# A change to a kernel

A Trainium2 kernel in raw Bass. Each change is traced through the code before it is run; then its result is given, and at the end why.

## The inputs

From the reference program:

~~~python
kernel_name = 'mk_gnn_preln_d2_gnn_r16_b816f7'
~~~

The reference program's inputs, by name, type and shape:

~~~text
x: float32 [6250, 128]
src: int32 [206250]
dst: int32 [206250]
L0_gnn_W_enc: float32 [128, 128]
L0_gnn_b_enc: float32 [128]
L0_gnn_msg_W1: float32 [2, 128, 256]
L0_gnn_msg_b1: float32 [2, 128]
L0_gnn_msg_W2: float32 [2, 128, 128]
L0_gnn_msg_b2: float32 [2, 128]
L0_gnn_upd_W: float32 [2, 128, 256]
L0_gnn_upd_b: float32 [2, 128]
L0_gnn_ln_g: float32 [2, 128]
L0_gnn_ln_b: float32 [2, 128]
L0_gnn_W_out: float32 [128, 128]
L0_gnn_b_out: float32 [128]
L1_gnn_Wl: float32 [3, 128, 128]
L1_gnn_bl: float32 [3, 128]
L1_gnn_Wr: float32 [3, 128, 128]
~~~

## The kernel

This version passes the check below. Parts that the changes do not touch are left out, as marked.

~~~python
from contextlib import ExitStack
import concourse.bass as bass
from concourse import mybir
F32 = mybir.dt.float32
BF16 = mybir.dt.bfloat16
I32 = mybir.dt.int32
F32R = mybir.dt.float32r
ALU = mybir.AluOpType
ACT = mybir.ActivationFunctionType
AX = mybir.AxisListType.X
N = 6250
E = 206250
D = 128
P = 125
NT = N // P
ET = E // P
PAIRS = ET // 2
L0 = 2
L1 = 3
EPS = 1e-5
PARTS = 3
ROW = PARTS * D
W = D + 1
CELL = 128
GROUP = 4
PAIRED = NT // 2
BODY = 2 * NT // GROUP
# ... lines 28 to 40 left out
BOTH = 2 * COLS
# ... lines 42 to 44 left out
GW = 32
# ... lines 46 to 61 left out
ENC, MSG, UPD_H, UPD_M, OUT, LIN_L, LIN_R = 0, 1, 5, 7, 9, 10, 13
NW = 16
CONSTANTS = 31
B_1, B_UPD, B_OUT, B_LIN = 0, 2, 4, 5
NB = 8
# ... lines 67 to 75 stand in the diff
DUOS = NT // 2
PER = TB // 2
TURN, MULT, SPLIT, LOW, TABLE = PER + 1, PER + 2, PER + 3, PER + 4, 2 * PER + 3
class Steps:
    def __init__(self, eng, sem):
        self.eng, self.sem, self.base, self.k, self.i, self.per = eng, sem, 0, 0, None, 0
    def now(self):
        return self.base + self.k if self.i is None else self.i * self.per + (self.base + self.k)
    def did(self, ins):
        ins.then_inc(self.sem, 1)
        self.k += 1
        return self.now()
    def after(self, value):
        self.eng.wait_ge(self.sem, value)
    def last(self):
        self.after(self.now())
    def enter(self, i, per):
        self.base, self.k, self.i, self.per = self.base + self.k, 0, i, per
    def leave(self, times):
        assert self.k == self.per, (self.k, self.per)
        self.base, self.k, self.i = self.base + times * self.per, 0, None
def build(nc, x, src, dst, W_enc, b_enc, msg_W1, msg_b1, msg_W2, msg_b2, upd_W, upd_b, ln_g, ln_b,
          W_out, b_out, Wl, bl, Wr, out):
    with ExitStack() as ctx:
        def sb(name, shape, dt=F32):
            return ctx.enter_context(nc.sbuf_tensor(name, shape, dt))
        def sem(name):
            return ctx.enter_context(nc.semaphore(name))
        table_dram = [nc.dram_tensor(f"table_{n}", [N, ROW], BF16, kind="Internal").ap() for n in "ab"]
        sums_dram = [nc.dram_tensor(f"sums_{u}", [N + P, W], F32, kind="Internal").ap() for u in range(2)]
# ... lines 106 to 111 left out
        Hs = Hf[0:P, :].rearrange("p (t d) -> p t d", d=D)
        H = Hs[:, 1:NT + 1, :]
        AGGf = sb("AGGf", [128, (NT + 1) * W])
        AGGs = AGGf[0:P, :].rearrange("p (t d) -> p t d", d=W)
        AGG = AGGs[:, 1:NT + 1, :]
# ... lines 117 to 119 left out
        tabf = sb("tabf", [128, 2 * half])
        tabr = nc.alloc_sbuf_tensor_at("tabr", [128, NT * 2 * D], F32R, offset=tab_at)
        TABR = tabr[0:P, :].rearrange("p (t c d) -> p t c d", t=NT, c=2)
        TAB = tabf[0:P, :].bitcast(BF16).rearrange("p (n t c d) -> p n t c d", n=2, t=NT, c=PARTS)
# ... lines 124 to 129 stand in the diff
        wT = sb("wT", [D, NW, D])
        wM = sb("wM", [D, L0, D])
        bias = sb("bias", [P, NB, D])
# ... lines 133 to 136 left out
        ident = sb("ident", [128, 128])
        before = sb("before", [P, P])
# ... lines 139 to 143 left out
        std = sb("std", [P, NT])
        rstd = sb("rstd", [P, NT])
# ... lines 146 to 152 stand in the diff
        col1 = sb("col1", [128, 128], BF16)
        row1 = sb("row1", [128, 1])
# ... lines 155 to 170 left out
        arena_words = 11790
        STAGE_WORDS = PB * 2 * D * 4 + 4 * 128
        arena_at = (nc.sbuf_base + 31) // 32 * 32
        arena = sb("arena", [128, arena_words])
# ... lines 175 to 179 left out
        def carver(memory, words):
            at = [0]
            def carve(shape, dt=F32):
                n = 1
                for k in shape[1:]:
                    n *= k
                size = (n + 1) // 2 if dt == BF16 else n
                a = memory[0:shape[0], at[0]:at[0] + size]
                at[0] += size
                assert at[0] <= words, (at[0], words)
                if dt != F32:
                    a = a.bitcast(dt)[:, 0:n]
# ... lines 192 to 203 stand in the diff
        raws = carve([P, 3, 2, 2, D])
        rests = carve([P, 3, 2, 2, D])
        selfm = carve([P, 3, 2, D])
        carve = carver(arena, arena_words)
# ... lines 208 to 215 left out
        earlier = carve([P, 2, P])
# ... lines 217 to 219 left out
        part = carve([P, 2, 2, D])
        msum = carve([P, 2, W])
        msg = carve([P, 2, W])
        carve = carver(arena, arena_words)
# ... lines 224 to 230 left out
        carve = carver(arena[:, STAGE_WORDS:], arena_words - STAGE_WORDS)
# ... lines 232 to 234 left out
        carve = carver(tabf[:, half:2 * half], half)
        slist[1][1] = carve([128, 2, 4 * RG * CELL], BF16)
        stack_in = [carve([96, RG, D], BF16) for _ in range(2)]
        carve = carver(arena, arena_words)
# ... lines 239 to 242 left out
        carve = carver(Hf, NT * D)
# ... lines 244 to 246 left out
        carve = carver(AGGf, NT * W)
# ... lines 248 to 252 left out
        carve = carver(tabf[:, (NW + L0) * D:half], half - (NW + L0) * D)
        from_slots = carve([128, RG, NT, KS], BF16)
        ovint = carve([128, RG, NT], I32)
        carve = carver(Hf, NT * D)
        dstl = carve([P, ET], I32)
        samp = carve([P, NT])
        carve = carver(AGGf, NT * W)
        less = carve([P, NT, RG * (NT + 2)], BF16)
        carve = carver(arena, arena_words)
# ... lines 262 to 264 left out
        scale = carve([128, 2, BOTH])
# ... lines 266 to 301 left out
        psum = ctx.enter_context(nc.psum_tensor("psum", [128, 8, 512], F32))
        bank = [psum[:, k, :] for k in range(8)]
# ... lines 304 to 307 left out
        psT = [bank[0], bank[1]]
        psO = bank[2:2 + PB]
# ... lines 310 to 320 left out
        m_aTc = sem("aggregate_turned_copied")
# ... lines 322 to 324 left out
        m_zs = sem("update_summed")
# ... lines 326 to 329 left out
        m_h = sem("hidden_turned_copied")
# ... lines 331 to 333 left out
        m_self = sem("self_message_ready")
        m_hi = sem("halves_high_ready")
# ... lines 336 to 355 stand in the diff
        g_zero = sem("general_sums_cleared_and_tables_stored")
        g_idx = sem("general_indices_copied")
        g_rows = [[sem(f"general_rows_gathered{k}_{u}") for u in range(2)] for k in range(L0 + L1 - 1)]
# ... lines 359 to 365 left out
        g_add = [[sem(f"general_sums_added{k}_{u}") for u in range(2)] for k in range((L0 + L1 + 1) // 2)]
        g_back = sem("general_sums_loaded")
# ... lines 368 to 411 left out
        l_list = sem("linear_slots_loaded")
# ... lines 413 to 422 left out
        l_add = sem("linear_part_added")
        l_agg = sem("linear_aggregate_copied")
# ... lines 425 to 428 left out
        def rows_of_x(dram, sbuf):
            by_row = dram.rearrange("(t p) d -> p t d", p=P)
            return [(by_row[a:b], sbuf[a:b]) for a, b in ((0, WIDE), (WIDE, P))]
# ... lines 432 to 435 left out
        def hold(eng, name, s, value):
            eng.wait_ge(s, value)
            eng.sem_inc(gate[name], 1)
# ... lines 439 to 520 left out
        def sort_pe(pe, prepare_weights):
# ... lines 522 to 568 left out
            def turn(m, starting=False):
                pe.wait_ge(o_S, m * 2 + 2)
                if not starting:
                    pe.wait_ge(o_ST, m)
                for u in range(2):
                    t = pe.transpose(psTurn[0:TURNED, u * CELL // 2:(u + 1) * CELL // 2].bitcast(BF16), Sb[:, u].rearrange("p a k g -> p (a k g)"),
                                     ident_bf[:])
                pe.wait_ge(m_n, m + 1)
                for w in range(2):
                    t = pe.transpose(psTurn[:, 256 + w * D:256 + w * D + P], xn[:, w, :], ident[0:P, 0:P])
                t.then_inc(o_turn, 1)
# ... lines 580 to 683 left out
        def sort_dve(dve, input_step):
# ... lines 685 to 698 left out
            def find_cells(m, v, tiles):
# ... lines 700 to 703 left out
                fr, to = node[:, 0, :], node[:, 1, :]
# ... lines 705 to 772 left out
            def pick_and_find(m, n, v, w, tiles, starting):
                def product(u):
                    return step.did(dve.tensor_tensor(pairs(prod), pairs(one_cell[:, u]),
                                                      pairs(ranks_bf[:, u].rearrange("p g (k c) -> p (g k) c", c=NT)), ALU.mult))
# ... lines 777 to 780 left out
                fr, to = node[:, 0, :], node[:, 1, :]
# ... lines 782 to 909 left out
        def before_it(i, k, pos, buffers, extra=0):
            at = pos % BODY
            last = at - buffers if at >= buffers else max(q for q in range(BODY) if q % buffers == at) - BODY
# ... lines 913 to 917 left out
        def part_sums(u, p, width):
            return psA[u][0:P, p * D:p * D + width].rearrange("p (o d) -> p o d", o=1)
# ... lines 920 to 935 left out
        def part_sums(u, p, width):
            return psA[u][0:P, p * D:p * D + width].rearrange("p (o d) -> p o d", o=1)
# ... lines 938 to 1047 left out
        def cells_pe(pe, l):
            for h in range(2):
                kk = 2 * l + h
                n, ks = VISIT[h], HALVES[h]
                def gather(i, pos):
# ... lines 1053 to 1061 left out
                    for g in range(RG):
                        for p in range(PARTS):
                            for j in range(RG):
                                q = j * GW
                                s = 4 * k + j
                                if s < NT:
                                    fr, rows = toN[:, b, g * CELL + q:g * CELL + q + GW], TAB[:, 0, s, p, :]
                                elif j == SPARE_J:
                                    fr, rows = ident_bf[:, g * GW:(g + 1) * GW], ovrows[:, p, :]
# ... lines 1071 to 1281 left out
        def counts_dve(dve, l):
            def onehots(i, pos):
# ... lines 1284 to 1287 left out
                for a, numbers in enumerate((col1, colg)):
                    o = dve.tensor_tensor(pairs(oneE[:, pos % RING, :, a, :]), columns(numbers, 126, GROUP),
                                          along(curS2[:, pos * GROUP:(pos + 1) * GROUP, a, :], 126), ALU.is_equal)
                o.then_inc(l_from, 1)
# ... lines 1292 to 1312 stand in the diff
                        widen(dve, dve.tensor_copy, i, l, q)
                        if q in (1, UNITS // 2 + 1):
                            far_onehots(i, q // (UNITS // 2))
                        if q == 3:
                            sums_kept(i, bass.ds(i * 2, 1), 1, -1)
# ... lines 1318 to 1324 stand in the diff
            with dve.Fori(0, PAIRED) as i:
                for pos in range(BODY):
# ... lines 1327 to 1330 left out
                    if pos == 4:
                        sums(i, bass.ds(i * 2, 1), 1, -1)
                    if pos == LAST[0] + 5:
                        sums(i, bass.ds(i * 2 + 1, 1), 0, LAST[0])
# ... lines 1335 to 1341 stand in the diff
                sp.wait_ge(m_low, (k + 1) * DUOS)
            else:
                sp.wait_ge(s_tab, (k - L0 + 1) * NB_LOOPS)
# ... lines 1345 to 1347 left out
            if k:
                sp.wait_ge(g_back, 32 * k)
            for u in range(2):
                sp.dma_start(sums_dram[u][0:N, :].rearrange("(t p) d -> p t d", p=P),
                             zrow[:].rearrange("p (o d) -> p o d", o=1).to_broadcast([P, NT, W])
                             ).then_inc(g_zero, 16)
            if k < L0:
                for n in range(2):
                    sp.dma_start(table_dram[n].rearrange("(t p) d -> p t d", p=P),
# ... lines 1357 to 1376 stand in the diff
            if k >= L0:
                hold(pool, "pool", h_rows, 32 * NB_LOOPS * (k + 1 - L0))
            hold(pool, "pool", g_zero, 32 * (k + 1 + min(k + 1, L0)))
            for u in range(2):
                pool.dma_start(sums_dram[u][N:N + P, :], zrow[:]).then_inc(g_add[k // 2][u], 16)
            tables = 2 if k < L0 else 1
            done = 2 * PAIRS * k + 2
            with pool.Fori(0, PAIRS) as i:
# ... lines 1385 to 1390 left out
                for u in range(2):
# ... lines 1392 to 1395 left out
                    for n in range(tables):
                        pool.indirect_dma_start(rows[:, u, n].rearrange("p c d -> p (c d)"), None, table_dram[n],
                                                bass.IndirectOffsetOnAxis(ap=(sidx, didx)[n][:, u:u + 1], axis=0)
                                                ).then_inc(rows_got(k)[u], 16)
                for u in range(2):
                    hold(pool, "pool", g_cp, i * 2 + (u + 1 + done))
# ... lines 1402 to 1431 stand in the diff
                for u in range(2):
                    pe.wait_ge(g_drep, i * 2 + (u - 1 + done))
                    pe.wait_ge(g_same, i * 2 + done)
                    pe.transpose(psD[u][0:P, 0:P], drep[:, u, :], ident[0:P, 0:P]).then_inc(g_dT, 1)
# ... lines 1436 to 1438 left out
                    pe.wait_ge(g_cp, i * 2 + done)
                    pe.matmul(psM[u][0:P, 0:W], same[:, u, :], msg[:, u, :], start=True, stop=True).then_inc(g_sum, 1)
# ... lines 1441 to 1462 stand in the diff
                for u in range(2):
                    act.wait_ge(g_sum, i * 2 + (u + 1 + done))
                    act.wait_ge(g_add[k // 2][u], i * 16 + added(k))
                    act.copy(msum[:, u, :], psM[u][0:P, 0:W]).then_inc(g_cp, 1)
# ... lines 1467 to 1479 left out
        def duo(q):
            return slice(2 * q, 2 * q + 2)
        def block_of(c):
            return slice(c * TB, (c + 1) * TB)
        def reused(eng, s, value):
            if value > 0:
                eng.wait_ge(s, value)
        def update_pe(pe, l, q):
            pe.wait_ge(m_aTc, l * DUOS + q + 1)
            reused(pe, m_zs, l * DUOS + q - 1)
            for w in range(2):
                to = psZ[q % 2][0:P, w * D:(w + 1) * D]
# ... lines 1492 to 1558 left out
        def first_act(act):
            act.wait_ge(o_move, 48 * RG)
            act.wait_ge(s_h, 1 + NB_LOOPS)
            for p in range(MULT, DUOS + LOW):
                split_act(act, 0, p)
        def std_act(act, c, n):
# ... lines 1565 to 1581 stand in the diff
                    reused(act, m_z, l * DUOS + q - 1)
                    act.copy(aT[:, q % 2, :, 0:P], psAT[q % 2][:, 0:2 * D].rearrange("k (w p) -> k w p", w=2)[:, :, 0:P]).then_inc(m_aTc, 1)
                if 0 <= p < DUOS and p % PER == PER - 1:
                    std_act(act, p // PER, norm_at(l, 0, p // PER))
                x = p - MULT
                if last and 0 <= x < DUOS and x % PER == PER - 1:
                    std_act(act, x // PER, norm_at(l, 1, x // PER))
                if 0 <= p - PER < DUOS:
                    q = p - PER
                    act.wait_ge(m_rs, norm_at(l, 0, q // PER) + 1)
# ... lines 1592 to 1595 left out
                if 0 <= p - TURN < DUOS:
                    q = p - TURN
                    act.wait_ge(m_nT, l * DUOS + q + 1)
                    act.activation(HT[:, duo(q), :], psNT[q % 2][:, 0:2 * D].rearrange("k (w p) -> k w p", w=2)[:, :, 0:P], ACT.Identity,
                                   bias=cols[:, C_B + l:C_B + l + 1], scale=cols[:, C_G + l:C_G + l + 1]).then_inc(m_h, 1)
# ... lines 1601 to 1603 left out
                if 0 <= p - TABLE < DUOS:
                    q = p - TABLE
# ... lines 1606 to 1618 stand in the diff
            order = sorted([(c * PER + PER - 1, 0, c) for c in range(NB_LOOPS)] + [(c * PER + PER - 1 + MULT, 1, c) for c in range(NB_LOOPS)])
            return l * NB_LOOPS + [o[1:] for o in order].index((second, c))
        def statistics_dve(dve, step, c, value):
            at = block_of(c)
            even, odd = stats[:, at, 0:3], stats[:, at, 3:6]
            dve.wait_ge(m_bn, value)
# ... lines 1625 to 1661 left out
        def between_dve(dve, step, l):
            last = l + 1 == L0
            if l == 0:
                dve.wait_ge(s_agg, 1)
                dve.tensor_copy(degc[:], AGG[:, :, D]).then_inc(m_deg, 1)
                dve.wait_ge(m_deg, 1)
# ... lines 1668 to 1676 stand in the diff
                    dve.wait_ge(m_spread, 2 * (l * DUOS + p + 1))
                    dve.tensor_tensor(AGG[:, duo(p), 0:D], psZ[p % 2][0:P, 0:2 * D].rearrange("p (t d) -> p t d", t=2), spread[:, p % 3], ALU.add
                                      ).then_inc(m_zs, 1)
                if last and 0 <= x < DUOS:
                    dve.wait_ge(m_ab, L0 * DUOS + x + 1)
                    dve.wait_ge(m_low, L0 * DUOS + x + 1)
                    dve.tensor_tensor(X[:, duo(x), :], X[:, duo(x), :], psAB[x % 2][0:P, 0:2 * D].rearrange("p (t d) -> p t d", t=2), ALU.add
                                      ).then_inc(m_raw, 1)
                if p < DUOS:
                    dve.wait_ge(m_zs, l * DUOS + p + 1)
# ... lines 1687 to 1700 left out
                if p < DUOS and p % PER == PER - 1:
                    scale_dve(dve, step, p // PER, norm_at(l, 0, p // PER))
                if not last:
# ... lines 1704 to 1722 stand in the diff
                               ).then_inc(m_low, 1)
        def first_pool(pool):
            hold(pool, "pool", o_ST, SORTS)
            for c in range(NB_LOOPS):
                pool.tensor_copy(HT[:, block_of(c), :], XT[:, block_of(c), :]).then_inc(s_h, 1)
            for q in range(DUOS):
                low_pool(pool, 0, q)
        def between_pool(pool, l):
            last = l + 1 == L0
# ... lines 1732 to 1744 left out
            for p in range(DUOS + LOW):
# ... lines 1746 to 1748 left out
                if last and 0 <= q < DUOS:
                    pool.tensor_tensor(X[:, duo(q), :], X[:, duo(q), :], bias[:, B_OUT:B_OUT + 1, :].to_broadcast([P, 2, D]), ALU.add).then_inc(m_low, 1)
                if p + 3 < DUOS:
                    bias_rows(p + 3)
                if not last and 0 <= p - LOW < DUOS:
# ... lines 1754 to 1808 stand in the diff
            with dve.Fori(0, PAIRS) as i:
                step.enter(i, 2 * (4 + (3 if k < L0 else 0)))
                now = [0, 0]
# ... lines 1812 to 1815 left out
                for u in range(2):
                    dve.wait_ge(g_dve, now[u])
# ... lines 1818 to 1841 left out
                if k < L0:
                    for u in range(2):
                        dve.wait_ge(g_dve, now[u])
                        now[u] = step.did(dve.tensor_tensor(part[:, u], part[:, u], rows[:, u, :, 2, :], ALU.add))
                    for u in range(2):
                        dve.wait_ge(g_dve, now[u])
                        now[u] = step.did(dve.tensor_tensor(part[:, u, 0, :], part[:, u, 0, :], part[:, u, 1, :], ALU.add))
                    for u in range(2):
                        dve.wait_ge(g_dve, now[u])
# ... lines 1851 to 1857 stand in the diff
            sp.dma_start(dstl, dst.rearrange("(p t) -> p t", p=P)).then_inc(o_dst, 16)
            for fr, to in rows_of_x(x, X):
                sp.dma_start(to, fr).then_inc(s_x, 16)
# ... lines 1861 to 1865 left out
            sp.wait_ge(s_agg, L0)
            for fr, to in rows_of_x(x, X):
                sp.dma_start(to, fr).then_inc(s_x, 16)
            sp.wait_ge(o_move, 48 * RG)
            sp.dma_start(regroup[:, :, :, 0:NT, :].rearrange("p a j t k -> p (a j) (t k)"), regroup_dram.rearrange("p a j e -> p (a j) e")
# ... lines 1871 to 1878 stand in the diff
        def _(pool):
            pool.memset(ones[:], 1.0).then_inc(s_pset, 1)
            pool.memset(ident[:], 0.0).then_inc(s_pset, 1)
# ... lines 1882 to 1884 left out
            pool.iota(junki, pattern=[[0, 1]], base=N, channel_multiplier=1).then_inc(s_pset, 1)
            pool.iota(counti, pattern=[[1, 128]], base=0, channel_multiplier=0).then_inc(s_pset, 1)
            pool.iota(rowi, pattern=[[0, 1]], base=1, channel_multiplier=1).then_inc(s_pset, 1)
            pool.iota(tilei[:, 0, :], pattern=[[P, NT + 2]], base=0, channel_multiplier=0).then_inc(s_pset, 1)
            pool.iota(tilei[:, 1, :], pattern=[[P, NT + 2]], base=-1, channel_multiplier=0).then_inc(s_pset, 1)
# ... lines 1890 to 1904 left out
            pool.affine_select(out=before[:], in_=ones[0:P, 0:P], compare_op=ALU.is_gt, fill=0.0, base=0,
                               pattern=[[-1, P]], channel_multiplier=1).then_inc(s_pset, 1)
            pool.wait_ge(s_pset, CONSTANTS - 1)
# ... lines 1908 to 1915 stand in the diff
                pool.sem_inc(empty, BODY)
            for empty in (f_toN, f_toE, f_gat, f_msg, f_sca):
                pool.sem_inc(empty, LEAD)
            for empty in f_add + l_ovd + f_cur[1:]:
                pool.sem_inc(empty, 1)
            pool.sem_inc(o_store[1], 16)
            for stored in l_keep:
                pool.sem_inc(stored, 16)
            for widened in l_cast:
                pool.sem_inc(widened, KEPT_BUFFERS)
# ... lines 1926 to 1928 left out
            def prepare_weights():
# ... lines 1930 to 1933 left out
                for l in range(L0):
                    pool.tensor_tensor(wT[:, UPD_H + l, :], wT[:, UPD_H + l, :], ident[:], ALU.add).then_inc(s_pset, 1)
                pool.tensor_copy(abias[:, 1, 1, :], bias[:, B_1 + 1, :])
                hold(pool, "pool", s_wTc, NW + 2 * L0 + 4)
                pool.tensor_tensor(abias[:, 0, 1, :], abias[:, 0, 1, :], bias[:, B_1, :], ALU.add).then_inc(s_pset, 1)
                pool.tensor_tensor(bias[:, B_UPD, :], bias[:, B_UPD, :], cupd[:], ALU.add).then_inc(s_pset, 1)
# ... lines 1940 to 1943 left out
            for l in range(L0):
# ... lines 1945 to 1952 stand in the diff
                pe.wait_ge(s_w, 16 * LOADS)
                for w in range(NW):
                    if w >= 2:
                        pe.wait_ge(s_wTc, w - 1)
                    pe.transpose(psT[w % 2][:, 0:D], wnat[:, w, :], ident[:]).then_inc(s_wT, 1)
# ... lines 1958 to 1973 left out
            for l in range(L0):
# ... lines 1975 to 1982 stand in the diff
            for l in range(L0):
# ... lines 1984 to 2005 left out
            def prepare_weights():
# ... lines 2007 to 2009 left out
                for l in range(L0):
                    act.wait_ge(s_wT, NW + l + 1)
                    act.copy(wM[:, l, :], psO[l][:, 0:D]).then_inc(s_wTc, 1)
                    act.copy(b2upd[:, l, :], psO[l][0:P, D:2 * D]).then_inc(s_wTc, 1)
                act.wait_ge(s_wT, NW + L0 + 1)
                act.copy(wT[:, MSG:MSG + 2, :].rearrange("k w d -> k (w d)"), psO[2][:, 0:2 * D]).then_inc(s_wTc, 1)
                act.copy(abias[:, 0].rearrange("p n d -> p (n d)"), psO[2][0:P, 2 * D:4 * D]).then_inc(s_wTc, 1)
                act.copy(wT[:, UPD_H, :], psO[3][:, 0:D]).then_inc(s_wTc, 1)
                act.copy(cupd[:], psO[3][0:P, D:2 * D]).then_inc(s_wTc, 1)
# ... lines 2019 to 2021 left out
            for l in range(L0):
# ... lines 2023 to 2032 stand in the diff
            gstep = Steps(dve, g_dve)
            dve.wait_ge(s_const, 1)
            for b in range(PARTS):
                step.did(dve.tensor_scalar(row32[b * GW:(b + 1) * GW], row1[b * GW:(b + 1) * GW], float(b * GW), None, ALU.subtract))
# ... lines 2037 to 2039 left out
            step.last()
            for g in range(1, RG):
                step.did(dve.memset(colg[g * GW:(g + 1) * GW, g * GW - 1:g * GW], -1.0))
            sort_dve(dve, step)
# ... lines 2044 to 2059 stand in the diff
def kernel(**inputs):
    import numpy as np
# ... lines 2062 to 2072 left out
~~~

## The check

Each version is built for the chip and then run in the instruction-level simulator with its race detector on. The run must end, and the outputs must be finite and agree with the reference within bounds. A version can fail by a data race, a semaphore race, a deadlock, NaN or inf, wrong values, a read of memory that it has not written, or a refusal by the build. The simulator fills memory that was never written with NaN and refuses most reads of bytes that still belong to an earlier tile.

## Change 1, to the kernel above

~~~diff
--- before.py
+++ after.py
@@ -67,9 +67,7 @@
 C_B2, C_G, C_B, C_ENC = 0, L0, 2 * L0, 3 * L0
 NC = 3 * L0 + 1
 LOADS = NW + L0 + NC + NB
-STAGES = ["lin0", "lin1", "lin2"]
 PB = 5
-STAGE0 = {name: PB + NT * k for k, name in enumerate(STAGES)}
 TB = 10
 NB_LOOPS = NT // TB
 assert NB_LOOPS * TB == NT and TB % 2 == 0 and TB % PB == 0
@@ -124,6 +122,7 @@
         wnat = tabf[:, 0:(NW + L0) * D].rearrange("p (w d) -> p w d", d=D)
         regroup = tabf[:, half:half + RG * (NT + 1) * KS].bitcast(BF16).rearrange("p (a j t k) -> p a j t k", a=2, j=RG, k=KS)
         AGG1 = tabf[0:P, 0:NT * W].rearrange("p (t d) -> p t d", d=W)
+        GSUM = [tabf[0:P, u * NT * D:(u + 1) * NT * D].rearrange("p (t d) -> p t d", d=D) for u in range(2)]
         HT = Hf.rearrange("p (t d) -> p t d", d=D)[:, 1:NT + 1, 0:P]
         X = tabf[0:P, NT * 2 * D:NT * 3 * D].rearrange("p (t d) -> p t d", d=D)
         XT = tabf[:, NT * 2 * D:NT * 3 * D].rearrange("p (t d) -> p t d", d=D)[:, :, 0:P]
@@ -146,7 +145,9 @@
         sq = sb("sq", [P, NT])
         shift = sb("shift", [P, NT])
         degc = sb("degc", [P, NT])
-        invdeg = sb("invdeg", [P, NT])
+        invdegs = sb("invdegs", [P, NT + 1])
+        invdeg = invdegs[:, 1:NT + 1]
+        acc = sb("acc", [P, 2, D])
         ones_bf = sb("ones_bf", [128, 128], BF16)
         ident_bf = sb("ident_bf", [128, 128], BF16)
         below_bf = sb("below_bf", [128, 128], BF16)
@@ -192,12 +193,9 @@
                 dims = " ".join(f"d{k}" for k in range(1, len(shape)))
                 return a.rearrange(f"p ({dims}) -> p {dims}", **{f"d{k}": shape[k] for k in range(1, len(shape))})
             return carve
-        carve = carver(arena, arena_words)
-        tile_in = carve([P, PB, 2, D])
+        carve = carver(arena, STAGE_WORDS)
         hT = carve([128, 2, 2, 128])
-        raw = carve([P, PB, 2, D])
-        rest = carve([P, PB, 2, D])
-        tmp = carve([P, PB, 2, D])
+        rest = carve([P, 3, 2, D])
         carve = carver(arena, STAGE_WORDS)
         aT = carve([128, 2, 2, 128])
         spread = carve([P, 3, 2, D])
@@ -336,20 +334,19 @@
         m_rest = sem("halves_rest_ready")
         m_mid = sem("halves_middle_ready")
         m_low = sem("halves_low_ready")
-        s_in = sem("tile_staged")
-        s_agg_in = sem("aggregate_staged")
-        s_tT = sem("tile_transposed")
-        s_tC = sem("tile_copied")
-        s_tO = sem("tile_product_ready")
-        s_tE = sem("tile_finished")
+        p_in = sem("root_bias_added")
+        p_turn = sem("linear_input_turned")
+        p_copy = sem("linear_input_copied")
+        p_prod = sem("linear_products_ready")
+        p_rows = sem("linear_table_rows_copied")
+        p_root = sem("linear_root_part_ready")
+        p_done = sem("linear_tile_finished")
         s_dve = sem("vector_step")
         s_var = sem("variance_ready")
         s_std = sem("std_ready")
         s_h = sem("hidden_ready")
-        s_relu = sem("hidden_rectified")
         s_tab = sem("linear_table_ready")
         s_agg = sem("aggregate_ready")
-        s_fin = sem("result_ready")
         s_out = sem("result_stored")
         s_pset = sem("constant_step")
         gate = {e: sem(f"gate_{e}") for e in ("act", "dve", "pool")}
@@ -1292,21 +1289,27 @@
             def far_onehots(i, u):
                 hold(dve, "dve", l_ovd[u], i + (l * PAIRED + 1))
                 dve.tensor_scalar(ovone[:, u, :], colg[:], ovto[:, bass.ds(i * 2 + u, 1)], None, ALU.is_equal).then_inc(l_ovo[u], 1)
+            def finish(i, at, u):
+                hold(dve, "dve", l_agg, i * 2 + (l * (NT + 1) + (2 if u == 0 else 1) + 2))
+                dve.scalar_tensor_tensor(out=AGGs[:, at, 0:D], in0=acc[:, u:u + 1, :], scalar=invdegs[:, at], in1=AGGs[:, at, 0:D],
+                                         op0=ALU.mult, op1=ALU.add).then_inc(p_done, 1)
             def sums(i, at, u, pos):
                 hold(dve, "dve", l_sum, group_done(i, l, pos))
                 add = add_parts(i, l, u)
-                dve.scalar_tensor_tensor(out=AGGs[:, at, 0:D], in0=Hs[:, at, :], scalar=selfs[0:P, at], in1=part_sums(u, 2, D),
+                dve.scalar_tensor_tensor(out=acc[:, u:u + 1, :], in0=Hs[:, at, :], scalar=selfs[0:P, at], in1=part_sums(u, 2, D),
                                          op0=ALU.mult, op1=ALU.add).then_inc(l_add, 1)
                 hold(dve, "dve", l_add, add)
-                dve.tensor_tensor(AGGs[:, at, 0:D], AGGs[:, at, 0:D], part_sums(u, 1, D), ALU.add).then_inc(l_add, 1)
+                dve.tensor_tensor(acc[:, u:u + 1, :], acc[:, u:u + 1, :], part_sums(u, 1, D), ALU.add).then_inc(l_add, 1)
                 hold(dve, "dve", l_add, add + 1)
-                dve.tensor_tensor(AGGs[:, at, 0:D], AGGs[:, at, 0:D], part_sums(u, 0, D), ALU.add).then_inc(l_agg, 1)
+                dve.tensor_tensor(acc[:, u:u + 1, :], acc[:, u:u + 1, :], part_sums(u, 0, D), ALU.add).then_inc(l_agg, 1)
+                finish(i, at, u)
             def sums_kept(i, at, u, q):
                 hold(dve, "dve", l_unit, i * UNITS + ((l - 1) * PAIRED * UNITS + q + 1 + UNIT_RING))
-                dve.scalar_tensor_tensor(out=AGGs[:, at, 0:D], in0=Hs[:, at, :], scalar=selfs[0:P, at], in1=part_sums(u, 1, D),
+                dve.scalar_tensor_tensor(out=acc[:, u:u + 1, :], in0=Hs[:, at, :], scalar=selfs[0:P, at], in1=part_sums(u, 1, D),
                                          op0=ALU.mult, op1=ALU.add).then_inc(l_add, 1)
                 hold(dve, "dve", l_add, i * 2 + (4 * PAIRED + 2 + (l - 1) * (NT + 1) + (1 if u == 0 else 0) + 1))
-                dve.tensor_tensor(AGGs[:, at, 0:D], AGGs[:, at, 0:D], part_sums(u, 0, D), ALU.add).then_inc(l_agg, 1)
+                dve.tensor_tensor(acc[:, u:u + 1, :], acc[:, u:u + 1, :], part_sums(u, 0, D), ALU.add).then_inc(l_agg, 1)
+                finish(i, at, u)
             if l:
                 with dve.Fori(0, PAIRED) as i:
                     for q in range(1, UNITS, 2):
@@ -1318,7 +1321,7 @@
                         if q == UNITS // 2 + 3:
                             sums_kept(i, bass.ds(i * 2 + 1, 1), 0, UNITS // 2 - 1)
                 sums_kept(PAIRED, slice(NT, NT + 1), 1, -1)
-                dve.wait_ge(l_agg, 2 + (NT + 1) * (l + 1))
+                dve.wait_ge(p_done, (NT + 1) * (l + 1))
                 dve.sem_inc(s_agg, 1)
                 return
             dve.wait_ge(l_clear, 3)
@@ -1335,7 +1338,7 @@
             for pos in range(2):
                 onehots(PAIRED, pos)
             sums(PAIRED, slice(NT, NT + 1), 1, -1)
-            dve.wait_ge(l_agg, 2 + (NT + 1) * (l + 1))
+            dve.wait_ge(p_done, (NT + 1) * (l + 1))
             dve.sem_inc(s_agg, 1)
         def general_sp(sp, k):
             if k < L0:
@@ -1357,20 +1360,8 @@
                                  TAB[:, n].rearrange("p t c d -> p t (c d)")).then_inc(g_zero, 16)
             for u in range(2):
                 sp.wait_ge(g_add[k // 2][u], added(k) + 16 * PAIRS)
-            for u, to in enumerate((AGG, AGG1)):
-                sp.dma_start(to, sums_dram[u][0:N, :].rearrange("(t p) d -> p t d", p=P)).then_inc(g_back, 16)
-        def staged(name):
-            return STAGE0[name] + 2 * STAGES.index(name)
-        def stage_pool(pool, name, ready, value):
-            base = staged(name)
-            hold(pool, "pool", s_tT, base)
-            hold(pool, "pool", ready, value)
-            with pool.Fori(0, NB_LOOPS) as i:
-                for t in range(TB):
-                    hold(pool, "pool", s_tT, i * TB + (base + t + 1 - PB))
-                    pool.tensor_copy(tile_in[:, t % PB, 0, :], H[:, bass.ds(i * TB + t, 1), :]).then_inc(s_in, 1)
-            hold(pool, "pool", s_in, base + NT)
-            pool.sem_inc(s_in, 2)
+            for u, to in enumerate((AGG, AGG1) if k < L0 else GSUM):
+                sp.dma_start(to, sums_dram[u][0:N, 0:to.shape[2]].rearrange("(t p) d -> p t d", p=P)).then_inc(g_back, 16)
         def general_pool(pool, k):
             hold(pool, "pool", s_e, 32 * (k + 1))
             pool.memset(msg[:, :, D:W], 1.0)
@@ -1402,30 +1393,6 @@
                     hold(pool, "pool", g_add[k // 2][u], i * 16 + added(k))
                     pool.indirect_dma_start(sums_dram[u], bass.IndirectOffsetOnAxis(ap=widx[:, u:u + 1], axis=0),
                                             msum[:, u, :], None, compute_op=ALU.add).then_inc(g_add[k // 2][u], 16)
-        def stage_pe(pe, name, products):
-            base, base_in = STAGE0[name], staged(name)
-            def turn(i, t):
-                u = t % 2
-                pe.wait_ge(s_in, i * TB + (base_in + t + 1))
-                m = pe.transpose(psT[u][:, 0:P], tile_in[:, t % PB, 0, :], ident[0:P, 0:P])
-                pe.wait_ge(s_agg_in, i * TB + (STAGES.index(name) * (NT + 1) + t + 1))
-                m = pe.transpose(psT[u][:, 128:128 + P], tile_in[:, t % PB, 1, :], ident[0:P, 0:P])
-                m.then_inc(s_tT, 1)
-            def multiply(i, t):
-                u = t % 2
-                pe.wait_ge(s_tC, i * TB + (base + t + 1))
-                pe.wait_ge(s_tE, i * TB + (base + t + 1 - PB))
-                for n, (which, rhs, at, stop) in enumerate(products):
-                    start = n == 0 or products[n - 1][3]
-                    m = pe.matmul(psO[t % PB][0:P, at:at + rhs.shape[1]], hT[:, u, which, 0:P], rhs, start=start, stop=stop)
-                m.then_inc(s_tO, 1)
-            turn(0, 0)
-            with pe.Fori(0, NB_LOOPS) as i:
-                for t in range(TB):
-                    turn(i, t + 1)
-                    multiply(i, t)
-            pe.wait_ge(s_tT, base_in + NT + 1)
-            pe.sem_inc(s_tT, 1)
         def general_pe(pe, k):
             done = 2 * PAIRS * k + 2
             with pe.Fori(0, PAIRS) as i:
@@ -1441,22 +1408,6 @@
         def norm_act(act):
             act.wait_ge(s_var, 1)
             act.activation(std[:], var[:], ACT.Sqrt, bias=eps[:]).then_inc(s_std, 1)
-        def stage_act(act, name):
-            base, base_in = STAGE0[name], staged(name)
-            act.wait_ge(s_tT, base_in)
-            hold(act, "act", s_agg, L0 + STAGES.index(name) + 1)
-            with act.Fori(0, NB_LOOPS) as i:
-                def copy(t):
-                    act.wait_ge(s_tT, i * TB + (base_in + t + 1))
-                    act.wait_ge(s_tO, i * TB + (base + t - 1))
-                    act.copy(hT[:, t % 2, :, 0:P], psT[t % 2][:, 0:256].rearrange("k (n p) -> k n p", n=2)[:, :, 0:P]).then_inc(s_tC, 1)
-                for t in range(TB):
-                    act.copy(tile_in[:, t % PB, 1, :], AGG[:, bass.ds(i * TB + t, 1), 0:D]).then_inc(s_agg_in, 1)
-                    if t >= 1:
-                        copy(t - 1)
-                copy(TB - 1)
-            act.wait_ge(s_agg_in, STAGES.index(name) * (NT + 1) + NT)
-            act.sem_inc(s_agg_in, 1)
         def general_act(act, k):
             done = 2 * PAIRS * k + 2
             with act.Fori(0, PAIRS) as i:
@@ -1565,17 +1516,10 @@
             act.wait_ge(s_var, n + 2)
             at = block_of(c)
             act.activation(std[:, at], var[:, at], ACT.Sqrt, bias=eps[:], scale=1.0 / D).then_inc(s_std, 1)
-        def table_block_act(act, c):
-            act.wait_ge(m_self, L0 * DUOS + (c + 1) * PER)
-            store_rows(act, c)
-            act.copy(TAB[:, 0, block_of(c), 0, :], H[:, block_of(c), :]).then_inc(m_hi, 1)
-        def table_middle_act(act, c):
-            act.wait_ge(m_rest, L0 * DUOS + c + 1)
-            act.copy(TAB[:, 0, block_of(c), 1, :], AGG[:, block_of(c), 0:D]).then_inc(m_mid, 1)
         def between_act(act, l):
             last = l + 1 == L0
             act.wait_ge(m_spread, 2 * l * DUOS + 1)
-            for p in range(-1, DUOS + (TABLE + 2 if last else LOW)):
+            for p in range(-1, DUOS + (TABLE if last else LOW)):
                 if p + 1 < DUOS:
                     q = p + 1
                     act.wait_ge(m_aT, l * DUOS + q + 1)
@@ -1606,13 +1550,8 @@
                     act.wait_ge(m_rs, norm_at(l, 1, q // PER) + 1)
                     for w in range(2):
                         t = 2 * q + w
-                        a = act.activation(H[:, t, :], X[:, t, :], ACT.Relu, bias=shift[:, t:t + 1], scale=rstd[:, t:t + 1])
+                        a = act.activation(AGG[:, t, 0:D], X[:, t, :], ACT.Relu, bias=shift[:, t:t + 1], scale=rstd[:, t:t + 1])
                     a.then_inc(m_self, 1)
-                    if q % PER == PER - 1:
-                        table_block_act(act, q // PER)
-                q = p - TABLE - 2
-                if 0 <= q < DUOS and q % PER == PER - 1:
-                    table_middle_act(act, q // PER)
         def norm_at(l, second, c):
             if l + 1 < L0:
                 return l * NB_LOOPS + c
@@ -1668,9 +1607,9 @@
                 dve.tensor_copy(AGG[:, :, D], selfs[0:P, 1:NT + 1])
                 a = step.did(dve.tensor_scalar(sq[:], degc[:], 1.0, None, ALU.max))
                 step.after(a)
-                step.did(dve.reciprocal(invdeg[:], sq[:]))
+                step.did(dve.reciprocal(invdeg, sq[:]))
                 step.last()
-            for p in range(DUOS + (TABLE + 3 if last else SPLIT)):
+            for p in range(DUOS + (MULT if last else SPLIT)):
                 x = p - MULT
                 if p < DUOS:
                     dve.wait_ge(m_z, l * DUOS + p + 1)
@@ -1704,19 +1643,6 @@
                     continue
                 if 0 <= x < DUOS and x % PER == PER - 1:
                     scale_dve(dve, step, x // PER, norm_at(l, 1, x // PER))
-                for lag, part in ((1, rest_block_dve), (3, low_block_dve)):
-                    q = p - TABLE - lag
-                    if 0 <= q < DUOS and q % PER == PER - 1:
-                        part(dve, q // PER)
-        def rest_block_dve(dve, c):
-            at = block_of(c)
-            dve.wait_ge(m_hi, L0 * DUOS + c + 1)
-            dve.tensor_tensor(AGG[:, at, 0:D], H[:, at, :], TAB[:, 0, at, 0, :], ALU.subtract).then_inc(m_rest, 1)
-        def low_block_dve(dve, c):
-            at = block_of(c)
-            dve.wait_ge(m_rest, L0 * DUOS + c + 1)
-            dve.wait_ge(m_mid, L0 * DUOS + c + 1)
-            dve.tensor_tensor(TAB[:, 0, at, 2, :], AGG[:, at, 0:D], TAB[:, 0, at, 1, :], ALU.subtract).then_inc(s_tab, 1)
         def low_pool(pool, l, q):
             hold(pool, "pool", m_mid, l * DUOS + q + 1)
             pool.tensor_tensor(TAB[:, :, duo(q), 2, :], rests[:, q % 3].rearrange("p t n d -> p n t d"), TAB[:, :, duo(q), 1, :], ALU.subtract
@@ -1754,55 +1680,95 @@
                     low_pool(pool, l + 1, p - LOW)
             if last:
                 hold(pool, "pool", m_low, (L0 + 1) * DUOS)
-        def linear_dve(dve, step, l):
-            base, last = STAGE0[f"lin{l}"], l == L1 - 1
-            with dve.Fori(0, NB_LOOPS) as i:
-                step.enter(i, (3 if last else 2) * TB)
-                now = {}
-                for t in range(TB + 3):
-                    if t >= 3:
-                        dve.wait_ge(s_dve, now[t - 3, 1])
-                        dve.sem_inc(s_tE, 1)
-                    if t < TB:
-                        dve.wait_ge(s_tO, i * TB + (base + t + 1))
-                        now[t, 0] = step.did(dve.tensor_tensor(tmp[:, t % PB, 0, :], psO[t % PB][0:P, D:2 * D], bias[:, B_LIN + l, :], ALU.add))
-                    if 1 <= t <= TB:
-                        r = t - 1
-                        to = raw[:, r % PB, 0:1, :] if last else H[:, bass.ds(i * TB + r, 1), :]
-                        hold(dve, "dve", s_dve, now[r, 0])
-                        now[r, 1] = step.did(dve.scalar_tensor_tensor(
-                            out=to, in0=psO[r % PB][0:P, 0:D].rearrange("p (o d) -> p o d", o=1), scalar=invdeg[:, bass.ds(i * TB + r, 1)],
-                            in1=tmp[:, r % PB, 0:1, :], op0=ALU.mult, op1=ALU.add))
-                    if 2 <= t <= TB + 1 and last:
-                        r = t - 2
-                        hold(dve, "dve", s_dve, now[r, 1])
-                        tile = X[:, bass.ds(i * TB + r, 1), :]
-                        step.did(dve.tensor_tensor(tile, tile, raw[:, r % PB, 0:1, :], ALU.add))
-                step.leave(NB_LOOPS)
-            step.last()
-            if last:
-                dve.sem_inc(s_fin, 1)
         def store_rows(act, c):
             at = slice(c * TB, (c + 1) * TB)
             for a, b in ((0, WIDE), (WIDE, P)):
                 act.dma_start(rows_dram.rearrange("(t p) d -> p t d", p=P)[a:b, at, :], H[a:b, at, :]).then_inc(h_rows, 16)
-        def table_act(act, l):
-            act.wait_ge(l_list, 16)
-            for c in range(NB_LOOPS):
-                act.wait_ge(s_relu, (l - 1) * NB_LOOPS + c + 1)
-                store_rows(act, c)
-                act.copy(TABR[:, c * TB:(c + 1) * TB, 0, :], H[:, c * TB:(c + 1) * TB, :]).then_inc(m_hi, 1)
-        def table_dve(dve, step, l):
-            step.last()
-            for c in range(NB_LOOPS + 1):
-                if c < NB_LOOPS:
-                    at = slice(c * TB, (c + 1) * TB)
-                    dve.tensor_scalar(H[:, at, :], H[:, at, :], 0.0, None, ALU.max).then_inc(s_relu, 1)
-                if c >= 1:
-                    at = slice((c - 1) * TB, c * TB)
-                    dve.wait_ge(s_relu, (l - 1) * NB_LOOPS + c)
-                    dve.wait_ge(m_hi, L0 * DUOS + l * NB_LOOPS + c)
-                    dve.tensor_tensor(TABR[:, at, 1, :], H[:, at, :], TABR[:, at, 0, :].bitcast(F32), ALU.subtract).then_inc(s_tab, 1)
+        def linear_at(l, q):
+            return l * DUOS + q + 1
+        def input_pe(pe, l):
+            if l:
+                pe.wait_ge(s_agg, L0 + l)
+            else:
+                pe.wait_ge(m_aTc, L0 * DUOS)
+                pe.wait_ge(m_zs, L0 * DUOS)
+                pe.wait_ge(m_h, L0 * DUOS)
+            weights = wT[:, LIN_L + l:LIN_R + l + 1:LIN_R - LIN_L, :]
+            for p in range(DUOS + 1):
+                if p < DUOS:
+                    if l == 0:
+                        pe.wait_ge(m_self, L0 * DUOS + p + 1)
+                    reused(pe, p_copy, linear_at(l, p - 2))
+                    for w in range(2):
+                        m = pe.transpose(psT[p % 2][:, w * D:w * D + P], AGG[:, 2 * p + w, 0:D], ident[0:P, 0:P])
+                    m.then_inc(p_turn, 1)
+                if p >= 1:
+                    q = p - 1
+                    pe.wait_ge(p_copy, linear_at(l, q))
+                    reused(pe, p_root, linear_at(l, q - 4))
+                    reused(pe, m_hi, L0 * DUOS + linear_at(l, q - 4))
+                    for w in range(2):
+                        m = pe.matmul(psO[q % 4][0:P, w * 2 * D:(w + 1) * 2 * D].rearrange("p (n d) -> p n d", n=2), hT[:, q % 2, w, 0:P], weights,
+                                      start=True, stop=True)
+                    m.then_inc(p_prod, 1)
+        def product(q, part):
+            return psO[q % 4][0:P, :].rearrange("p (t n d) -> p t n d", t=2, n=2)[:, :, part, :]
+        def input_act(act, l):
+            if l == 0:
+                act.wait_ge(l_list, 16)
+            for p in range(DUOS + 3):
+                if p < DUOS:
+                    act.wait_ge(p_turn, linear_at(l, p))
+                    reused(act, p_prod, linear_at(l, p - 2))
+                    act.activation(hT[:, p % 2, :, 0:P], psT[p % 2][:, 0:2 * D].rearrange("k (w p) -> k w p", w=2)[:, :, 0:P], ACT.Relu
+                                   ).then_inc(p_copy, 1)
+                q = p - 1
+                if 0 <= q < DUOS:
+                    act.wait_ge(p_prod, linear_at(l, q))
+                    act.copy(TABR[:, duo(q), 0, :] if l else TAB[:, 0, duo(q), 0, :], product(q, 0)).then_inc(m_hi, 1)
+                q = p - 3
+                if 0 <= q < DUOS:
+                    if l == 0:
+                        act.wait_ge(m_rest, L0 * DUOS + q + 1)
+                        act.copy(TAB[:, 0, duo(q), 1, :], rest[:, q % 3]).then_inc(m_mid, 1)
+                    if q % PER == PER - 1:
+                        act.wait_ge(p_rows, linear_at(l, q))
+                        store_rows(act, q // PER)
+        def input_dve(dve, l):
+            for p in range(DUOS + 1):
+                if p < DUOS:
+                    dve.wait_ge(p_prod, linear_at(l, p))
+                    dve.tensor_copy(H[:, duo(p), :], product(p, 0)).then_inc(p_rows, 1)
+                    if l == L1 - 1:
+                        if p == 0:
+                            dve.wait_ge(p_in, NB_LOOPS)
+                        dve.tensor_tensor(AGG[:, duo(p), 0:D], product(p, 1), X[:, duo(p), :], ALU.add).then_inc(p_root, 1)
+                    else:
+                        dve.tensor_tensor(AGG[:, duo(p), 0:D], product(p, 1), bias[:, B_LIN + l:B_LIN + l + 1, :].to_broadcast([P, 2, D]), ALU.add
+                                          ).then_inc(p_root, 1)
+                q = p - 1
+                if 0 <= q < DUOS:
+                    dve.wait_ge(p_rows, linear_at(l, q))
+                    dve.wait_ge(m_hi, L0 * DUOS + linear_at(l, q))
+                    if l:
+                        low = dve.tensor_tensor(TABR[:, duo(q), 1, :], H[:, duo(q), :], TABR[:, duo(q), 0, :].bitcast(F32), ALU.subtract)
+                        if q % PER == PER - 1:
+                            low.then_inc(s_tab, 1)
+                    else:
+                        reused(dve, m_low, (L0 + 1) * DUOS + q - 2 if q > 2 else 0)
+                        dve.tensor_tensor(rest[:, q % 3], H[:, duo(q), :], TAB[:, 0, duo(q), 0, :], ALU.subtract).then_inc(m_rest, 1)
+        def input_pool(pool, l):
+            if l == 0:
+                for q in range(DUOS):
+                    hold(pool, "pool", m_mid, L0 * DUOS + q + 1)
+                    pool.tensor_tensor(TAB[:, 0, duo(q), 2, :], rest[:, q % 3], TAB[:, 0, duo(q), 1, :], ALU.subtract).then_inc(m_low, 1)
+                    if q % PER == PER - 1:
+                        hold(pool, "pool", m_low, (L0 + 1) * DUOS + q + 1)
+                        pool.sem_inc(s_tab, 1)
+            if l == 1:
+                for c in range(NB_LOOPS):
+                    pool.tensor_tensor(X[:, block_of(c), :], X[:, block_of(c), :], bias[:, B_LIN + 2:B_LIN + 3, :].to_broadcast([P, TB, D]), ALU.add
+                                       ).then_inc(p_in, 1)
         def general_dve(dve, step, k):
             tables = 2 if k < L0 else 1
             done = 2 * PAIRS * k + 2
@@ -1851,7 +1817,14 @@
                         dve.tensor_scalar(msg[:, u, 0:D], part[:, u, 0, :], 0.0, None, ALU.max).then_inc(g_msg, 1)
                 step.leave(PAIRS)
             dve.wait_ge(g_back, 32 * (k + 1))
-            dve.tensor_tensor(AGG[:], AGG, AGG1, ALU.add).then_inc(s_agg, 1)
+            if k < L0:
+                dve.tensor_tensor(AGG[:], AGG, AGG1, ALU.add).then_inc(s_agg, 1)
+                return
+            a = step.did(dve.tensor_tensor(GSUM[0], GSUM[0], GSUM[1], ALU.add))
+            step.after(a)
+            a = step.did(dve.tensor_tensor(GSUM[0], GSUM[0], invdeg.rearrange("p (t o) -> p t o", o=1).to_broadcast([P, NT, D]), ALU.mult))
+            step.after(a)
+            dve.tensor_tensor(AGG[:, :, 0:D], AGG[:, :, 0:D], GSUM[0], ALU.add).then_inc(s_agg, 1)
         block = ctx.enter_context(nc.Block())
         @block.sync
         def _(sp):
@@ -1871,8 +1844,8 @@
                          ).then_inc(l_list, 16)
             for k in range(L0, L0 + L1):
                 edge_sp(sp, k, miss)
-            sp.wait_ge(s_fin, 1)
-            for to, fr in rows_of_x(out, X):
+            sp.wait_ge(s_agg, L0 + L1)
+            for to, fr in rows_of_x(out, AGG[:, :, 0:D]):
                 sp.dma_start(to, fr).then_inc(s_out, 16)
             sp.wait_ge(s_out, 32)
         @block.gpsimd
@@ -1908,8 +1881,6 @@
             pool.tensor_copy(ident_bf[:], ident[:]).then_inc(s_pset, 1)
             pool.wait_ge(s_pset, CONSTANTS)
             pool.sem_inc(s_const, 1)
-            for empty in (s_in, s_tT, s_tC, s_tO, s_tE):
-                pool.sem_inc(empty, PB)
             for empty in (g_msg, g_widx, g_same, g_cp, g_sum, l_agg):
                 pool.sem_inc(empty, 2)
             for empty in (l_from, l_C, l_Cc, l_sum):
@@ -1945,8 +1916,8 @@
                 edge_pool(pool, l, miss)
                 between_pool(pool, l)
             for l in range(L1):
+                input_pool(pool, l)
                 edge_pool(pool, L0 + l, miss)
-                stage_pool(pool, f"lin{l}", s_agg, L0 + l + 1)
         @block.tensor
         def _(pe):
             def prepare_weights():
@@ -1975,8 +1946,8 @@
                 edge_pe(pe, l, miss)
                 between_pe(pe, l)
             for l in range(L1):
+                input_pe(pe, l)
                 edge_pe(pe, L0 + l, miss)
-                stage_pe(pe, f"lin{l}", [(0, wT[:, LIN_R + l, :], D, True), (1, wT[:, LIN_L + l, :], 0, True)])
         @block.scalar
         def _(act):
             loads = [(wnat[:, ENC, :], W_enc), (wnat[:, OUT, :], W_out)]
@@ -2023,10 +1994,8 @@
                 edge_act(act, l, miss)
                 between_act(act, l)
             for l in range(L1):
-                if l:
-                    table_act(act, l)
+                input_act(act, l)
                 edge_act(act, L0 + l, miss)
-                stage_act(act, f"lin{l}")
         @block.vector
         def _(dve):
             step = Steps(dve, s_dve)
@@ -2044,16 +2013,15 @@
             miss = load_flag(dve)
             dve.memset(Hs[:, 0, :], 0.0)
             dve.memset(AGGs[:, 0, :], 0.0)
+            dve.memset(invdegs[:, 0:1], 0.0)
             first_dve(dve)
             for l in range(L0):
                 edge_dve(dve, gstep, l, miss)
                 between_dve(dve, step, l)
             for l in range(L1):
-                if l:
-                    table_dve(dve, step, l)
+                input_dve(dve, l)
                 dve.wait_ge(s_tab, (l + 1) * NB_LOOPS)
                 edge_dve(dve, gstep, L0 + l, miss)
-                linear_dve(dve, step, l)
 _INS = ["x", "src", "dst", "L0_gnn_W_enc", "L0_gnn_b_enc", "L0_gnn_msg_W1", "L0_gnn_msg_b1", "L0_gnn_msg_W2",
         "L0_gnn_msg_b2", "L0_gnn_upd_W", "L0_gnn_upd_b", "L0_gnn_ln_g", "L0_gnn_ln_b", "L0_gnn_W_out",
         "L0_gnn_b_out", "L1_gnn_Wl", "L1_gnn_bl", "L1_gnn_Wr"]
~~~

### Trace

1. The hunks in order.
- Constants: `STAGES`, `STAGE0` go.
- `GSUM` views tabf words 0..12799. `invdegs [P, NT+1]` and `acc [P,2,D]` are new.
- Arena: `tile_in`, `raw`, `tmp` go; `hT` and a smaller `rest` stay.
- Semaphores: eight go, seven `p_*` come.
- `counts_dve`: sums go to `acc`, and `finish` adds them to AGG.
- General path: GSUM load and a new tail. Stage functions go.
- `between_*`: the last layer's ReLU goes to AGG; table blocks leave.
- `input_pe/act/dve/pool` use psT, psO[0..3], hT, rest, TAB/TABR, H, AGG, X.
- Output is read from AGG; the calls are reordered.

2. Is the algebra the same? It was relu(inv·(agg(h)@Wl) + h@Wr + b). Now H = h@Wl is aggregated and AGG starts at h@Wr + b. `wT[:, LIN_L + l:LIN_R + l + 1:LIN_R - LIN_L, :]` gives indices 10,13 for l=0 and 12,15 for l=2. So `product(q,0)` is Wl and `product(q,1)` is Wr. ReLU is applied in the hT copy, harmlessly twice at l=0. The last layer adds X, to which pool added `B_LIN + 2` = 7. The aggregation is linear, so scaling by `invdegs` afterwards is equal.

3. Arena. `hT` is 512 words and `rest` 768, below 5632. They lie over `aT` and `spread`. aT's last matmul precedes p_turn on the PE, whose matmuls complete in program order. DVE's own reads of spread end before its first rest write. `rest[q % 3]` at q=3 waits for m_low = 75+1, the low part of q=0; q=24 waits for 75+22, the low part of q=21. Each is the right predecessor.

4. PE pipeline at l=0. p=0: m_self 51, two transposes, p_turn 1. p=1: turn 1, then q=0 waits p_copy 1 and makes p_prod 1. p=2: the psT reuse waits p_copy 1. ACT p=2 waits p_prod 1 before rewriting hT[0]. q=4 reuses psO[0] and waits p_root 1, m_hi 51; p_root follows DVE's part-0 read in order. For l=0, q=0, m_hi >= 47 is already met. At l=1, q=0 the values are p_root 22 and m_hi 72, both reached. At l=0, q=24 waits p_root 21. No cycle: DVE q needs m_low of q-3, whose rest ACT copies at its trip q, before needing DVE's later work.

5. Could PSUM still hold between-layer results? PE waits m_aTc, m_zs and m_h at 50, covering psAT, psZ and psNT. psAB is read by DVE under m_raw. The bank numbers of those names stand in left-out lines. The four psO and two psT banks used number six, exactly what the three waits cover; the remaining pair is not settled by the printed lines.

6. Two matmuls with `start=True` write columns 0..255 and 256..511 of one bank. The second clears has_written bits, not data, and neither half accumulates. Per the Trainium skill's page "PSUM — Partial Sum Buffer", only a later accumulation would be hurt.

7. ACT's `m_hi` copy and DVE's `tensor_copy(H...)` both read `product(q,0)` after the same p_prod, unordered. The same page says two engines reading one bank and quadrant at once raise PSUM_COLLISION on the chip. Nothing in the diff orders these reads. As data they are two reads and no byte is changed, so no value can differ between schedules of a byte-level model. Whether the check's detector counts bank overlap between two reads is not shown. This remains an open risk.

8. AGG ownership. ACT writes AGG duo q at lag 13, after m_nT for that duo at lag 6 and after the second norm. DVE overwrites AGG duo p only after p_prod(p), which follows PE's transposes of it. Degree column D is outside `0:D`. H aliases HT, whose PE reads precede p_prod in order.

9. `finish`. l_agg starts at 2. At l=0, i=0, u=1 it is 3, and the wait is 0+1+2=3. u=0: 4 and 4. i=12, u=0: 28 and 28. Last: i=25, u=1: 53 and 53. For l=1 both sides add 51. p_done gets 51 per layer, matching `(NT + 1) * (l + 1)`. Slot 0 is multiplied by the zero memset into `invdegs[:, 0:1]`, and real tiles never read it. AGG's earlier DVE write is ordered by s_tab: at l≥1 the last `low` follows it, and at l=0 the chain m_rest, m_mid, m_low follows it.

10. Tables. l=0: 25 m_mid, 25 m_low, and pool adds five to s_tab. l≥1: `low.then_inc` at q=4,9,14,19,24 gives five. `store_rows` comes five times with p_rows waited, so h_rows gains 160 per layer, equal to `32 * NB_LOOPS`.

11. X. Pool's add at l=1 has no direct wait. Pool already held m_mid 75, which ACT raises after all its reads of X; DVE's reads come before m_rs. DVE waits p_in 5 before using X at l=2. Words 12800..19199 are clear of TABR and GSUM.

12. General path. `GSUM` holds two 6400-word blocks. SP waited s_tab, so table writers are done. DRAM slices `0:128` match the shape. The multiply and the last add wait on step values, and `enter` folds the extra two steps into base. `to_broadcast` of invdeg is [P,NT,D]. Each new DVE instruction has at most one PSUM input.

13. Removed waits. SP's s_fin becomes s_agg 5, raised after p_done 153 or by the last general add. Pool no longer stalls in `stage_pool`, so it can reach the next `edge_pool` early; its general work holds s_e and h_rows, while the cell-path lines are left out. The declared sizes grow by 1028 bytes per partition; the total cannot be formed. Semaphores fall by one.

14. The counts, aliases and data order close wherever they are printed. The riskiest new access is the pair of ACT and DVE reads of one psO bank, which change no bytes. Next is reusing psO[0] at l=0, closed for psZ and psNT by the m_zs and m_h waits. A pass is forecast, with a bank conflict as the main alternative.

Verdict before the run: it passes the check (chance of passing: 70 in 100).

### Result

The version failed with a data race.

~~~text
PsumBankConflict: PSUM bank conflict (core 0): Activation READ(psum) and the earlier DVE READ(psum) both use PSUM bank 2, partitions 0-31, and nothing orders them: the earlier instruction is DVE instruction #5868 and engine Activation is only synchronized with DVE instructions through #5866.
Prior Instruction I-15131 : DVE TensorTensor out=[dt.float32@AGGf_set+129:[[6579, 125], [129, 2], [1, 128]]] in=[dt.float32@psum_set+1152:[[4096, 125], [256, 2], [1, 128]], dt.float32@bias_set+640:[[1024, 125], [0, 2], [1, 128]]] op=AluOpType.add  update:S[linear_root_part_ready]++1
Current Instruction I-11473 : ACT TensorCopy wait:S[linear_products_ready]>=1 out=[dt.bfloat16@tabf_set:[[38400, 125], [384, 2], [1, 128]]] in=[dt.float32@psum_set+1024:[[4096, 125], [256, 2], [1, 128]]]  update:S[halves_high_ready]++1
~~~

## Trying a fix

Steps 7 and 14 named this pair of reads as the open risk. In `input_act`, the first `m_hi` copy (`linear_products_ready` >= 1) meets DVE #5868, the `p_root` add, in PSUM bank 2, partitions 0-31; #5868 reads part 1, not step 7's part 0. Copying from H after `p_rows` leaves DVE the only reader.

~~~diff
--- before.py
+++ after.py
@@ -1725,6 +1725,6 @@
                 q = p - 1
                 if 0 <= q < DUOS:
-                    act.wait_ge(p_prod, linear_at(l, q))
-                    act.copy(TABR[:, duo(q), 0, :] if l else TAB[:, 0, duo(q), 0, :], product(q, 0)).then_inc(m_hi, 1)
+                    act.wait_ge(p_rows, linear_at(l, q))
+                    act.copy(TABR[:, duo(q), 0, :] if l else TAB[:, 0, duo(q), 0, :], H[:, duo(q), :]).then_inc(m_hi, 1)
                 q = p - 3
                 if 0 <= q < DUOS:
~~~

ACT then reads no psO bank, while `p_rows` orders DVE's write of H before the copy; the values are the same. DVE raises `p_rows` for duo q before needing `m_hi` for q, and its preceding tail needs only q-1, so no cycle forms. No count or space changes. PE still waits `p_root` before bank reuse. The main risk is a later fault in the edge paths, whose waits are partly left out. Chance of passing: 72 in 100.

The patched version passed the check.

The pass confirms that removing ACT's read of `psO` cures the fault; the patched version was not run on a chip. ACT gives up reading the product beside DVE's H copy. The forecast's "its preceding tail needs only q-1" is off: that tail serves q-2, at l = 0 also `m_low` for q-5, so its conclusion holds. PE's `m_hi` wait in `input_pe` guards no ACT read of `psO` now; the `p_root` wait covers DVE's two reads.

## Why change 1 failed

The rule, from the message and the Trainium skill's page "PSUM — Partial Sum Buffer", goes by bank and quadrant, reads against reads included; disjoint columns do not help. Before the change, `linear_dve` alone read `psO` in this phase, and `table_act` copied from H. A chip can be harmed: the same page reports that overlapping ScalarE and VectorE reads raise `PSUM_COLLISION` and mostly return wrong data.

The trace in hindsight. Step 7 found the place and then left it open. It cited the page's collision rule, yet set it aside because "no byte is changed". The same page states that colliding readers mostly get wrong data, and it includes a ScalarE read with a VectorE read. The check's text does not name a PSUM bank conflict, so whether its detector counts one between two reads was open until the run. That rule, with `dve.wait_ge(p_prod, linear_at(l, p))` and `act.wait_ge(p_prod, linear_at(l, q))`, was still enough to name a real fault on the chip before the run.

Step 7 also paired ACT with `tensor_copy(H...)` only. The `p_root` add on `product(p, 1)` reads the same bank and was left out. Step 14 repeated "which change no bytes" and ranked an unordered access behind a pass.

Step 4 checked the waits that protect PE's reuse of `psO`, but not ACT against DVE. The waits that it counts for that reuse recount correctly, as do the per-layer counts in steps 9 and 10. The patched version leaves those counts unchanged.

To carry over. When two engines access PSUM, check whether they share a bank and quadrant; two accesses there that nothing orders are a fault, even if both are reads and at disjoint columns. One matmul increment that releases both ScalarE and VectorE is a place to look.
